# Attention stage: row-maximum subtraction split into 32-row matmuls for the unbiased layer, and a two-accumulator softmax denominator on GpSimd

A Trainium2 kernel in raw Bass, reviewed for correctness before it was run.

## The reference

~~~python
import numpy as np
import jax
import jax.numpy as jnp
def _softmax(x, axis=-1):
    return jax.nn.softmax(x, axis=axis)
def _gelu(x):
    return jax.nn.gelu(x, approximate=True)
def _silu(x):
    return jax.nn.silu(x)
def _sigmoid(x):
    return jax.nn.sigmoid(x)
def _layernorm(x, axis=-1, eps=1e-05):
    m = jnp.mean(x, axis=axis, keepdims=True)
    v = jnp.var(x, axis=axis, keepdims=True)
    return (x - m) / jnp.sqrt(v + eps)
def _scatter_add(tgt, idx, src, axis=0):
    return tgt.at[idx].add(src)
def _segment_sum(src, seg, n):
    return jax.ops.segment_sum(src, seg, n)
kernel_name = 'mk_recurrent_d2_jaxref_r8_68408b'
def setup_inputs(seed: int=0):
    np.random.seed(seed)
    _w = jnp.asarray
    def _L0_attn_setup():
        import jax, jax.numpy as jnp
        import numpy as np
        B, S, D_IN = (2, 256, 128)
        H, D_HEAD = (16, 64)
        key = jax.random.key(seed)
        k1, k2, k3 = jax.random.split(key, 3)
        x = jax.random.normal(k1, (B, S, D_IN), dtype=jnp.float32)
        kernel = jax.random.normal(k2, (3, H, D_IN, D_HEAD), dtype=jnp.float32) * np.float32(np.sqrt(2.0 / D_IN))
        WO = jax.random.normal(k3, (1, H * D_HEAD, D_IN), dtype=jnp.float32) * np.float32(np.sqrt(2.0 / (H * D_HEAD)))
        return {'x': x, 'kernel': kernel, 'WO': WO}
    _L0_attn_in = _L0_attn_setup()
    def _L0_ffn_setup():
        import jax, jax.numpy as jnp
        import numpy as np
        EMB = 128
        FF = 4 * EMB
        def _ternary(w):
            scale = jnp.maximum(jnp.mean(jnp.abs(w)), 1e-08)
            w_t = jnp.clip(jnp.round(w / scale), -1.0, 1.0)
            return w + jax.lax.stop_gradient(w_t - w)
        key = jax.random.key(seed)
        kx, k1, k2, kb1, kb2 = jax.random.split(key, 5)
        x = jax.random.normal(kx, (4, 256, EMB), dtype=jnp.float32)
        lim1 = 1.0 / np.sqrt(EMB)
        lim2 = 1.0 / np.sqrt(FF)
        W1 = jax.random.uniform(k1, (FF, EMB), jnp.float32, -lim1, lim1)
        b1 = jax.random.uniform(kb1, (FF,), jnp.float32, -lim1, lim1)
        W2 = jax.random.uniform(k2, (EMB, FF), jnp.float32, -lim2, lim2)
        b2 = jax.random.uniform(kb2, (EMB,), jnp.float32, -lim2, lim2)
        return {'x': x, 'W1': W1, 'b1': b1, 'W2': W2, 'b2': b2}
    _L0_ffn_in = _L0_ffn_setup()
    def _L1_attn_setup():
        import jax, jax.numpy as jnp
        import numpy as np
        B, S, D_MODEL, H, D = (2, 256, 128, 16, 64)
        SCALE = 1.0 / float(np.sqrt(D))
        def _rope(t, c, s):
            d2 = t.shape[-1] // 2
            t1, t2 = (t[..., :d2], t[..., d2:])
            return jnp.concatenate([t1 * c - t2 * s, t1 * s + t2 * c], axis=-1)
        key = jax.random.key(seed)
        ks = jax.random.split(key, 5)
        x = jax.random.normal(ks[0], (B, S, D_MODEL), jnp.float32)
        qkv_w = jax.random.normal(ks[1], (3 * H * D, D_MODEL), jnp.float32) * 0.02
        out_w = jax.random.normal(ks[2], (D_MODEL, H * D), jnp.float32) * 0.02
        bias_p = jax.random.uniform(ks[3], (H, 1, 1), jnp.float32) * 2.0
        bias_a = jax.random.uniform(ks[4], (H, 1, 1), jnp.float32)
        rope_freqs = 10000.0 ** (-jnp.arange(D // 2, dtype=jnp.float32) / (D // 2))
        return {'x': x, 'qkv_w': qkv_w, 'out_w': out_w, 'bias_p': bias_p, 'bias_a': bias_a, 'rope_freqs': rope_freqs}
    _L1_attn_in = _L1_attn_setup()
    def _L1_ffn_setup():
        import jax, jax.numpy as jnp
        import numpy as np
        B, S, D, F, E = (4, 256, 128, 512, 8)
        LN_EPS = 1e-05
        key = jax.random.key(seed)
        ks = jax.random.split(key, 6)
        sc = 0.02
        return {'x': jax.random.normal(ks[0], (B, S, D), dtype=jnp.float32), 'Wr': jax.random.normal(ks[1], (D, E), dtype=jnp.float32) * sc, 'br': jnp.zeros((E,), jnp.float32), 'ln_g': jnp.ones((D,), jnp.float32), 'ln_b': jnp.zeros((D,), jnp.float32), 'W1': jax.random.normal(ks[2], (E, D, F), dtype=jnp.float32) * sc, 'b1': jnp.zeros((E, F), jnp.float32), 'W2': jax.random.normal(ks[3], (E, F, D), dtype=jnp.float32) * sc, 'b2': jnp.zeros((E, D), jnp.float32)}
    _L1_ffn_in = _L1_ffn_setup()
    _d = {'L0_attn_x': _L0_attn_in['x'], 'L0_attn_kernel': _L0_attn_in['kernel'], 'L0_attn_WO': _L0_attn_in['WO'], 'L0_ffn_W1': _L0_ffn_in['W1'], 'L0_ffn_b1': _L0_ffn_in['b1'], 'L0_ffn_W2': _L0_ffn_in['W2'], 'L0_ffn_b2': _L0_ffn_in['b2'], 'L1_attn_qkv_w': _L1_attn_in['qkv_w'], 'L1_attn_out_w': _L1_attn_in['out_w'], 'L1_attn_bias_p': _L1_attn_in['bias_p'], 'L1_attn_bias_a': _L1_attn_in['bias_a'], 'L1_attn_rope_freqs': _L1_attn_in['rope_freqs'], 'L1_ffn_Wr': _L1_ffn_in['Wr'], 'L1_ffn_br': _L1_ffn_in['br'], 'L1_ffn_ln_g': _L1_ffn_in['ln_g'], 'L1_ffn_ln_b': _L1_ffn_in['ln_b'], 'L1_ffn_W1': _L1_ffn_in['W1'], 'L1_ffn_b1': _L1_ffn_in['b1'], 'L1_ffn_W2': _L1_ffn_in['W2'], 'L1_ffn_b2': _L1_ffn_in['b2']}
    _x0 = _d['L0_attn_x']
    _d['L0_attn_x'] = jax.random.normal(jax.random.fold_in(jax.random.key(seed), 1), (1, 2048, 128), dtype=_x0.dtype)
    del _x0
    return _d
def reference(L0_attn_x, L0_attn_kernel, L0_attn_WO, L0_ffn_W1, L0_ffn_b1, L0_ffn_W2, L0_ffn_b2, L1_attn_qkv_w, L1_attn_out_w, L1_attn_bias_p, L1_attn_bias_a, L1_attn_rope_freqs, L1_ffn_Wr, L1_ffn_br, L1_ffn_ln_g, L1_ffn_ln_b, L1_ffn_W1, L1_ffn_b1, L1_ffn_W2, L1_ffn_b2):
    def _L0_attn_ref(x, kernel, WO):
        import jax, jax.numpy as jnp
        import numpy as np
        B, S, D_IN = (2, 256, 128)
        H, D_HEAD = (16, 64)
        b, s, _ = x.shape
        h, d = (kernel.shape[1], kernel.shape[3])
        q = jnp.einsum('bsm,hmd->bhsd', x, kernel[0])
        k = jnp.einsum('bsm,hmd->bhsd', x, kernel[1])
        v = jnp.einsum('bsm,hmd->bhsd', x, kernel[2])
        scale = jnp.float32(1.0 / (d * d * h))
        scores = jnp.einsum('bhsd,bhtd->bhst', q, k) * scale
        attn = jax.nn.softmax(scores, axis=-1)
        out = jnp.einsum('bhst,bhtd->bhsd', attn, v)
        out = jnp.transpose(out, (0, 2, 3, 1)).reshape(b, s, d * h)
        out = jnp.einsum('bsf,fm->bsm', out, WO[0])
        return out
    def _L0_ffn_ref(x, W1, b1, W2, b2):
        import jax, jax.numpy as jnp
        import numpy as np
        EMB = 128
        FF = 4 * EMB
        def _ternary(w):
            scale = jnp.maximum(jnp.mean(jnp.abs(w)), 1e-08)
            w_t = jnp.clip(jnp.round(w / scale), -1.0, 1.0)
            return w + jax.lax.stop_gradient(w_t - w)
        h = jnp.einsum('bsd,fd->bsf', x, _ternary(W1)) + b1
        h = jax.nn.gelu(h, approximate=False)
        out = jnp.einsum('bsf,df->bsd', h, _ternary(W2)) + b2
        return out
    def _L1_attn_ref(x, qkv_w, out_w, bias_p, bias_a, rope_freqs):
        import jax, jax.numpy as jnp
        import numpy as np
        B, S, D_MODEL, H, D = (2, 256, 128, 16, 64)
        SCALE = 1.0 / float(np.sqrt(D))
        def _rope(t, c, s):
            d2 = t.shape[-1] // 2
            t1, t2 = (t[..., :d2], t[..., d2:])
            return jnp.concatenate([t1 * c - t2 * s, t1 * s + t2 * c], axis=-1)
        Bb, Ss, _ = x.shape
        qkv = (x @ qkv_w.T).reshape(Bb, Ss, 3, H, D)
        q = qkv[:, :, 0].transpose(0, 2, 1, 3)
        k = qkv[:, :, 1].transpose(0, 2, 1, 3)
        v = qkv[:, :, 2].transpose(0, 2, 1, 3)
        pos = jnp.arange(Ss, dtype=jnp.float32)
        ang = pos[:, None] * rope_freqs[None, :]
        c = jnp.cos(ang)[None, None]
        s = jnp.sin(ang)[None, None]
        q = _rope(q, c, s)
        k = _rope(k, c, s)
        scores = jnp.einsum('bhqd,bhkd->bhqk', q, k) * SCALE
        p = jnp.maximum(bias_p, 0.01)
        a = jnp.maximum(bias_a, 0.01)
        dist = jnp.abs(pos[None, :] - pos[:, None])
        kb = -p * jnp.log1p(a * dist)
        attn = jax.nn.softmax(scores + kb[None], axis=-1)
        out = jnp.einsum('bhqk,bhkd->bhqd', attn, v)
        out = out.transpose(0, 2, 1, 3).reshape(Bb, Ss, H * D)
        return out @ out_w.T
    def _L1_ffn_ref(x, Wr, br, ln_g, ln_b, W1, b1, W2, b2):
        import jax, jax.numpy as jnp
        import numpy as np
        B, S, D, F, E = (4, 256, 128, 512, 8)
        LN_EPS = 1e-05
        tokens_shape = x.shape[:-1]
        xt = x.reshape(-1, x.shape[-1])
        router_logits = xt @ Wr + br
        router_probs = jax.nn.softmax(router_logits, axis=-1)
        gates = jnp.max(router_probs, axis=-1, keepdims=True)
        idx = jnp.argmax(router_probs, axis=-1)
        onehot = jax.nn.one_hot(idx, E, dtype=xt.dtype)
        mu = jnp.mean(xt, axis=-1, keepdims=True)
        var = jnp.mean(jnp.square(xt - mu), axis=-1, keepdims=True)
        xn = (xt - mu) * jax.lax.rsqrt(var + LN_EPS) * ln_g + ln_b
        h = jnp.einsum('te,td,edf->tf', onehot, xn, W1) + b1[idx]
        h = jax.nn.relu(h)
        y = jnp.einsum('te,tf,efd->td', onehot, h, W2) + b2[idx]
        y = y * gates
        return y.reshape(tokens_shape + (y.shape[-1],))
    x = L0_attn_x
    xn = _layernorm(x, axis=-1)
    s = _L0_attn_ref(xn, L0_attn_kernel, L0_attn_WO)
    g = _silu(_L0_ffn_ref(xn, L0_ffn_W1, L0_ffn_b1, L0_ffn_W2, L0_ffn_b2))
    x = x + s * g
    xn = _layernorm(x, axis=-1)
    s = _L1_attn_ref(xn, L1_attn_qkv_w, L1_attn_out_w, L1_attn_bias_p, L1_attn_bias_a, L1_attn_rope_freqs)
    g = _silu(_L1_ffn_ref(xn, L1_ffn_Wr, L1_ffn_br, L1_ffn_ln_g, L1_ffn_ln_b, L1_ffn_W1, L1_ffn_b1, L1_ffn_W2, L1_ffn_b2))
    x = x + s * g
    return x
_drawn_inputs = setup_inputs
def setup_inputs(seed=0):
    import zlib
    import numpy as np
    out = dict(_drawn_inputs(seed))
    spreads = {'L1_ffn_br': (0.0, 0.8),
     'L1_ffn_ln_g': (1.0, 0.6),
     'L1_ffn_ln_b': (0.0, 0.8),
     'L1_ffn_b1': (0.0, 0.8),
     'L1_ffn_b2': (0.0, 0.8)}
    factors = {'L0_ffn_b1': 8.0,
     'L0_ffn_b2': 8.0,
     'L1_attn_qkv_w': 8.0,
     'L1_attn_out_w': 8.0,
     'L1_attn_bias_p': 8.0,
     'L1_attn_bias_a': 8.0,
     'L1_attn_rope_freqs': 8.0,
     'L1_ffn_Wr': 8.0,
     'L1_ffn_W1': 8.0,
     'L1_ffn_W2': 8.0}
    for name, (base, spread) in spreads.items():
        noise = np.random.default_rng([zlib.crc32(name.encode()), seed]).standard_normal(out[name].shape)
        drawn = base * np.exp(spread * noise) if base else spread * noise
        out[name] = jnp.asarray(drawn.astype(out[name].dtype))
    for name, factor in factors.items():
        out[name] = (out[name] * factor).astype(out[name].dtype)
    return out
~~~

## The kernel before

This version passed the check below.

Parts that the change does not touch are left out, as marked.

~~~python
import concourse.bass as bass
from concourse import mybir
from contextlib import ExitStack
F32 = mybir.dt.float32
F16 = mybir.dt.float16
BF16 = mybir.dt.bfloat16
ALU = mybir.AluOpType
ACT = mybir.ActivationFunctionType
AX = mybir.AxisListType
P = 128
D = 128
S = 2048
H = 16
DH = 64
NT = S // P
QC = 512
NC = S // QC
NCH = H * NC
NS = NT // 2
FF = 512
FT = FF // P
NE = 8
LN_EPS = 1e-05
PEAK_MIN = 1e-15
MAXROW = P
RING = 6
LAG = 2
ROUND = 12582912.0
LINE = 2 * S
SEGS = P // H
SEG = LINE // SEGS
BW = S - P + S - QC + QC
AHEAD = 2
NJ = 8
ROW_STEP, OUT_STEPS = 5, (3, 7)
class Memory:
    def __init__(self, nc, ctx):
        self.nc, self.ctx = nc, ctx
    def sb(self, name, shape, dt=F32):
        return self.ctx.enter_context(self.nc.sbuf_tensor(name, shape, dt))
    def ps(self, name, shape, dt=F32):
        return self.ctx.enter_context(self.nc.psum_tensor(name, shape, dt))
    def sem(self, name):
        return self.ctx.enter_context(self.nc.semaphore(name))
def flat(ap):
    return ap.rearrange("p a b -> p (a b)")
def constants_stage(nc, k, x):
    with ExitStack() as ctx:
        m = Memory(nc, ctx)
        zeroed, made, loaded = m.sem("c_zeroed"), m.sem("c_made"), m.sem("c_loaded")
        block = ctx.enter_context(nc.Block())
        @block.sync
        def _(sp):
            sp.dma_start(k.x[:, :, :], x.rearrange("a (t p) m -> p (a t) m", p=P)).then_inc(loaded, 16)
            sp.wait_ge(loaded, 16)
        @block.gpsimd
        def _(pool):
            nc.gpsimd.memset(k.ident[:, :], 0.0).then_inc(zeroed, 1)
            nc.gpsimd.memset(k.ones[:, :], 1.0)
            pool.wait_ge(zeroed, 1)
            nc.gpsimd.affine_select(out=k.ident[:, :], in_=k.ident[:, :], compare_op=ALU.not_equal, fill=1.0,
                                    base=0, pattern=[[-1, P]], channel_multiplier=1).then_inc(made, 1)
            pool.wait_ge(made, 1)
            nc.gpsimd.tensor_copy(k.ident16[:, :], k.ident[:, :])
def layernorm_stage(nc, k, tag, src, dst, dstT, affine=None):
    with ExitStack() as ctx:
# ... lines 67 to 75 left out
        def _(ve):
# ... lines 77 to 81 left out
            ve.wait_ge(mv_done, NT)
            nc.vector.tensor_scalar(std[:, :], mv[:, :, 1], LN_EPS, None, ALU.add).then_inc(var_done, 1)
            ve.wait_ge(std_done, 1)
            nc.vector.reciprocal(rstd[:, :], std[:, :]).then_inc(rstd_done, 1)
# ... lines 86 to 88 left out
            for t in range(NT):
# ... lines 90 to 93 left out
                else:
# ... lines 95 to 98 left out
                    ve.wait_ge(scaled, 2 * t + 2)
                    nc.vector.tensor_tensor(dst[:, t, :], dst[:, t, :], shift, ALU.add).then_inc(tile_done, 1)
        @block.tensor
        def _(pe):
# ... lines 103 to 113 left out
def ternary_ffn_stage(nc, k, t_in, gate, w0, w0_loaded):
    with ExitStack() as ctx:
# ... lines 116 to 118 left out
        NW = 3 * H * DH // P
        NG = (NW + H) // 4
# ... lines 121 to 149 left out
        def _(sp):
# ... lines 151 to 153 left out
            sp.dma_start(bias1[:, :], b1.rearrange("(j p) -> p j", p=P),
                         allow_slow_non_contiguous=True).then_inc(loaded, 16)
            sp.dma_start(bias2[:, :], b2.rearrange("(a d) -> a d", a=1)).then_inc(loaded, 16)
            for q in range(P // 32):
                sp.dma_start(freq[32 * q:32 * q + 32, :], t_in["L1_attn_rope_freqs"].rearrange("(d a) -> d a", a=1),
                             allow_slow_non_contiguous=True).then_inc(freq_loaded, 16)
            for dst, src in ((k.slope, t_in["L1_attn_bias_p"]), (k.rate, t_in["L1_attn_bias_a"])):
                sp.dma_start(dst[:, :], bass.AP(src.tensor, src.offset, [[1, H], [0, P // H], [1, 1]]),
                             allow_slow_non_contiguous=True).then_inc(slopes_loaded, 16)
            sp.dma_start(raw[:, :, :], Wqkv.rearrange("(t p) m -> p t m", p=P)).then_inc(raw_loaded, 16)
            for half in range(2):
                sp.dma_start(out2[:, :, half, :], Wo.rearrange("m (h d) -> m h d", h=H)).then_inc(out_loaded, 16)
        @block.gpsimd
        def _(pool):
            nc.gpsimd.iota(pos, pattern=[[1, S]], base=0, channel_multiplier=0).then_inc(positions, 1)
            nc.gpsimd.iota(placei[:, :], pattern=[[1, 1]], base=0, channel_multiplier=1).then_inc(positions, 1)
            nc.gpsimd.iota(linei[:, :], pattern=[[1, SEG]], base=-(S - 1), channel_multiplier=0).then_inc(positions, 1)
        @block.scalar
        def _(act):
# ... lines 173 to 175 left out
            for i in range(2):
                act.wait_ge(turned, i + 1)
                nc.scalar.activation(wT[:, i, :], ps[:, 1 + i, :], ACT.Copy).then_inc(copied, 1)
            for j in range(FT):
                for c in range(NC):
                    n = NC * j + c
                    act.wait_ge(up, n + 1)
                    nc.scalar.activation(hT[:, j, c * QC:(c + 1) * QC], ps[:, n % 4, :], ACT.Gelu,
                                         bias=bias1[:, j:j + 1]).then_inc(act_done, 1)
            act.wait_ge(lined, 1)
            nc.scalar.activation(k.line[:, :], k.line[:, :], ACT.Abs).then_inc(logged, 1)
# ... lines 187 to 189 left out
            for g in range(NG):
# ... lines 191 to 195 left out
                else:
                    dst = flat(k.wo1[:, n - NW:n - NW + 4, :])
                nc.scalar.activation(dst, ps[:, g % 4, :], ACT.Copy).then_inc(w_copied, 1)
            for i in range(2):
                act.wait_ge(reduced, i + 1)
# ... lines 201 to 205 left out
        def _(ve):
# ... lines 207 to 213 left out
            for i in range(2):
                link(nc.vector.reduce_sum(part[:, i:i + 1], mag[:, i, :], AX.X))
            ve.wait_ge(summed, 1)
            link(nc.vector.tensor_scalar(scale[:, :], ps[:, 0, 0:2], 1.0 / (FF * D), 1e-08, ALU.mult, ALU.max))
            link(nc.vector.tensor_scalar(above[:, :], scale[:, :], 0.5, None, ALU.mult))
            link(nc.vector.tensor_scalar(below[:, :], scale[:, :], -0.5, None, ALU.mult))
            for i in range(2):
# ... lines 221 to 223 left out
                link(nc.vector.tensor_tensor(t[:, i, :], t[:, i, :], w[:, i, :], ALU.subtract))
                nc.vector.tensor_tensor(t[:, i, :], t[:, i, :], w[:, i, :], ALU.add).then_inc(scaled, 1)
            ve.wait_ge(slopes_loaded, 32)
            link(nc.vector.tensor_scalar(k.rate[:, :], k.rate[:, :], 0.01, None, ALU.max))
# ... lines 228 to 235 left out
            link(nc.vector.tensor_copy(k.line[:, :], linei[:, :]))
            nc.vector.tensor_scalar(k.line[:, :], k.line[:, :], place[:, 0:1], None, ALU.add).then_inc(lined, 1)
            ve.wait_ge(w0_loaded, 80)
            peak_of_weights(nc, ve, link, w0, 3, hi[:, 0:3], lo[:, 0:3], k.amax[:, 0:3])
# ... lines 240 to 242 left out
            for i in range(2):
# ... lines 244 to 249 left out
                if i == 0:
                    link(nc.vector.tensor_scalar(r, r, HALF_PI, None, ALU.add))
                nc.vector.tensor_scalar(r, r, PI_INSIDE, -PI_INSIDE, ALU.min, ALU.max).then_inc(reduced, 1)
            ve.wait_ge(raw_loaded, 16)
            peak_of_weights(nc, ve, link, raw.rearrange("p (i t) m -> p i (t m)", i=3), 3, hi[:, 3:6], lo[:, 3:6],
                            k.amax[:, 3:6])
        @block.tensor
        def _(pe):
            pe.wait_ge(chain, 2)
            nc.tensor.matmul(ps[:, 0, 0:2], k.ones[:, 0:P], part[:, :], start=True, stop=True).then_inc(summed, 1)
            for i in range(2):
                pe.wait_ge(scaled, i + 1)
                for j in range(FT):
                    last = nc.tensor.transpose(ps[:, 1 + i, j * P:(j + 1) * P], t[:, i, j * P:(j + 1) * P],
                                               k.ident[:, :])
                last.then_inc(turned, 1)
            pe.wait_ge(copied, 2)
            for j in range(FT):
                for c in range(NC):
# ... lines 269 to 271 left out
                    nc.tensor.matmul(ps[:, n % 4, :], wT[:, 0, j * P:(j + 1) * P], k.xnT[:, c * QC:(c + 1) * QC],
                                     start=True, stop=True).then_inc(up, 1)
            pe.wait_ge(act_done, FT * NC)
            pe.wait_ge(raw_loaded, 16)
            pe.wait_ge(out_loaded, 32)
            for g in range(NG):
                if g >= 4:
                    pe.wait_ge(w_copied, g - 3)
                for q in range(4):
                    n = 4 * g + q
                    src = raw[:, n, :] if n < NW else out2[:, n - NW, :, :].rearrange("p a d -> p (a d)")
                    last = nc.tensor.transpose(ps[:, g % 4, q * P:(q + 1) * P], src, k.ident[:, :])
                last.then_inc(w_turned, 1)
            for q in range(NT):
                o = ps[:, 4 + q // 4, (q % 4) * P:(q % 4 + 1) * P]
# ... lines 287 to 290 left out
                if q % 4 == 3:
                    last.then_inc(down, 1)
def peak_of_weights(nc, ve, link, w, n, hi, lo, amax):
    for i in range(n):
# ... lines 295 to 307 left out
TWO_PI_PARTS = (6.28125, 2029.0 / 2**20, 2 * 3.141592653589793 - 6.28125 - 2029.0 / 2**20)
HALF_PI = 1.5707963267948966
PI_INSIDE = 3.1415925
def qkv_stage(nc, k, layer, w, rope=None):
    rotate = rope is not None
    with ExitStack() as ctx:
# ... lines 314 to 319 left out
        NB = 4
# ... lines 321 to 329 left out
        NV = NT
# ... lines 331 to 416 left out
        def _(act):
            for n in range(NV):
                act.wait_ge(job, n + 1)
                nc.scalar.activation(k.va[:, n, 0:512], ps[:, n % NB, 0:512], ACT.Copy).then_inc(high, 1)
            for j, (pr, i, half) in enumerate(pairs):
                n = NV + j
# ... lines 423 to 428 left out
                else:
                    act.wait_ge(job, n + 1)
                    src = ps[:, n % NB, :]
                nc.scalar.activation(oh[:, b, half * 1024:(half + 1) * 1024], src, ACT.Copy).then_inc(high, 1)
        @block.gpsimd
        def _(pool):
            if rotate:
                nc.gpsimd.tensor_copy(flat(k.wo[:, :, :]), flat(k.wo1[:, :, :]))
                for j in range(len(pairs)):
                    pool.wait_ge(prod, 2 * j + 2)
                    nc.gpsimd.tensor_tensor(t1[:, j % 3, :], t1[:, j % 3, :], t2[:, j % 3, :], ALU.add)\
                      .then_inc(rot, 1)
            else:
                pool.wait_ge(sloped, 1)
                nc.gpsimd.tensor_scalar(k.line[:, :], k.line[:, :], k.slope[:, 0:1], None, ALU.mult).then_inc(line_done, 1)
        @block.tensor
        def _(pe):
            if layer == 0:
                nc.tensor.transpose(ps[0:6, 0, 0:P], k.amax[:, :], k.ident[:, :]).then_inc(turned, 1)
                pe.wait_ge(scaled, 1)
                nc.tensor.matmul(ps[:, 1, 0:6], k.ones[0:6, 0:P], diag[:, :], start=True, stop=True).then_inc(peaked, 1)
                pe.wait_ge(wready, 1)
            for n in range(NV):
# ... lines 452 to 454 left out
                for c in range(2):
                    last = nc.tensor.matmul(ps[:, n % NB, c * 512:(c + 1) * 512], k.xnT[:, n * P:(n + 1) * P],
                                            w[:, 2, c * 512:(c + 1) * 512], start=True, stop=True)
                last.then_inc(job, 1)
            pe.wait_ge(wready, 2 if rotate else 3)
            for j, (pr, i, half) in enumerate(pairs):
                if rotate:
# ... lines 462 to 466 left out
                    for c in range(2):
                        q0 = half * 1024 + c * 512
                        for u, mat in enumerate((w, wsw)):
                            last = nc.tensor.matmul(ps[:, 2 * (j % 2) + u, c * 512:(c + 1) * 512],
                                                    mat[:, i, pr * P:(pr + 1) * P], k.xnT[:, q0:q0 + 512],
                                                    start=True, stop=True)
                    last.then_inc(job, 1)
                    continue
                n = NV + j
                pe.wait_ge(low, n - NB + 1)
                pe.wait_ge(high, n - NB + 1)
                for c in range(2):
                    q0 = half * 1024 + c * 512
                    last = nc.tensor.matmul(ps[:, n % NB, c * 512:(c + 1) * 512], w[:, i, pr * P:(pr + 1) * P],
                                            k.xnT[:, q0:q0 + 512], start=True, stop=True)
                last.then_inc(job, 1)
def attention_stage(nc, k, layer, bias=False):
    with ExitStack() as ctx:
        m = Memory(nc, ctx)
        g = f"a{layer}_"
        qh, ql = m.sb(g + "qh", [P, 2 * S], F16), m.sb(g + "ql", [P, 2 * S], F16)
        kh, kl = m.sb(g + "kh", [P, 2 * S], F16), m.sb(g + "kl", [P, 2 * S], F16)
        lower = m.sb(g + "lower", [P, P], F16)
        rows = m.sb(g + "rows", [P, 2, QC], F16)
        m4w = m.sb(g + "m4w", [P, 4, P], F16)
        mx, m4 = m.sb(g + "mx", [P, 4, 2]), m.sb(g + "m4", [P, 4])
        rs = m.sb(g + "rs", [P, 2, 2])
        total = m.sb(g + "total", [P, 2, 2 * QC])
        osb = m.sb(g + "osb", [P, QC])
        prob = k.room[:, :].rearrange("p (r w) -> p r w", r=RING)
        st = m.ps(g + "st", [P, 2, 2 * QC])
        jb = m.ps(g + "jb", [P, 2 * QC])
        ov = m.ps(g + "ov", [P, QC])
        xb = m.ps(g + "xb", [P, QC])
        if bias:
            tab = m.sb(g + "tab", [P, 2, BW])
            junk = m.sb(g + "junk", [P, 2 * QC], BF16)
        ones_set, loaded = m.sem(g + "ones_set"), m.sem(g + "loaded")
        max_ready, max_done = m.sem(g + "max_ready"), m.sem(g + "max_done")
        merged, m4_done = m.sem(g + "merged"), m.sem(g + "m4_done")
        row_ready, row_done = m.sem(g + "row_ready"), m.sem(g + "row_done")
        st_ready, exp_done, added = m.sem(g + "st_ready"), m.sem(g + "exp_done"), m.sem(g + "added")
        zeroed, summed, folded = m.sem(g + "zeroed"), m.sem(g + "summed"), m.sem(g + "folded")
        pv_done, ov_saved = m.sem(g + "pv_done"), m.sem(g + "ov_saved")
        proj_ready, proj_done, rs_done = m.sem(g + "proj_ready"), m.sem(g + "proj_done"), m.sem(g + "rs_done")
        st_read = added if bias else exp_done
        loads = 8 + (1 if bias else 0)
        pool_adds = NS - 1
        block = ctx.enter_context(nc.Block())
        def summed_by(step):
            n, s = divmod(step, NS)
            return pool_adds * n + min(max(1, s), pool_adds)
        @block.sync
        def _(sp):
            for h in range(H):
                if h >= 1:
                    sp.wait_ge(loaded, 16 * loads * h)
                if h >= 2:
                    sp.wait_ge(st_read, NS * NC * (h - 1))
                at = slice((h % 2) * S, (h % 2 + 1) * S)
                pr, half = h // 2, slice((h % 2) * DH, (h % 2 + 1) * DH)
                for low in (slice(0, DH), slice(DH, P)):
                    sp.dma_start(qh[low, at], k.qk_high[0, pr][half, :]).then_inc(loaded, 16)
                    sp.dma_start(kh[low, at], k.qk_high[1, pr][half, :]).then_inc(loaded, 16)
                    sp.dma_start(ql[low, at], k.qk_low[0, pr][half, :]).then_inc(loaded, 16)
                    sp.dma_start(kl[low, at], k.qk_low[1, pr][half, :]).then_inc(loaded, 16)
                if bias:
                    sp.dma_start(tab[:, h % 2, :], k.bias_rows(h)).then_inc(loaded, 16)
        @block.tensor
        def _(pe):
            def maxima(n, j):
# ... lines 538 to 543 left out
                k0 = base + (j % 2) * 2 * QC
                nc.tensor.matmul(jb[:, 0:QC], qh[0:DH, q0:q0 + P], kh[0:DH, k0:k0 + QC], start=True, stop=True)
                nc.tensor.matmul(jb[:, QC:2 * QC], qh[DH:P, q0:q0 + P], kh[DH:P, k0 + QC:k0 + 2 * QC],
                                 start=True, stop=True).then_inc(max_ready, 1)
            def row(n):
                pe.wait_ge(m4_done, n + 1)
                if n >= 2:
                    pe.wait_ge(proj_done, 2 * (n - 2) + 1)
                for t in range(4):
                    last = nc.tensor.matmul(xb[:, t * P:(t + 1) * P], m4w[:, t, :], k.ident16[:, :],
                                            start=True, stop=True)
                last.then_inc(row_ready, 1)
            def scores(n, s):
                step = NS * n + s
                base = (n // NC % 2) * S
                q0 = base + (n % NC) * QC
                if s == 0:
                    pe.wait_ge(row_done, n + 1)
                if step >= 2:
                    pe.wait_ge(st_read, step - 1)
                for r, (keys, queries) in enumerate(((kh, qh), (kh, ql), (kl, qh), (lower, rows))):
                    for t in range(2):
                        half = slice(t * DH, (t + 1) * DH)
                        k0 = base + (2 * s + t) * P
                        w = lower[half, :] if r == 3 else keys[half, k0:k0 + P]
                        x = rows[half, n % 2, :] if r == 3 else queries[half, q0:q0 + QC]
                        last = nc.tensor.matmul(st[:, step % 2, t * QC:(t + 1) * QC], w, x,
                                                start=(r == 0), stop=(r == 3))
                last.then_inc(st_ready, 1)
            def values(n, s):
                step = NS * n + s
                pe.wait_ge(exp_done, step + 1)
                if s == 0 and n >= 1:
                    pe.wait_ge(ov_saved, n)
                h = n // NC
                for t in range(2):
                    last = nc.tensor.matmul(ov[t * DH:(t + 1) * DH, :], k.va[:, 2 * s + t, h * DH:(h + 1) * DH],
                                            prob[:, step % RING, t * QC:(t + 1) * QC],
                                            start=(s == 0), stop=(s == NS - 1))
                last.then_inc(pv_done, 1)
            def project(n, e):
                if e == 0:
                    pe.wait_ge(ov_saved, n + 1)
                    pe.wait_ge(folded, n + 1)
                    pe.wait_ge(row_done, n + 1)
                    if n >= 1:
                        pe.wait_ge(proj_done, 2 * n)
                else:
                    pe.wait_ge(row_done, min(n + 3, NCH))
                    pe.wait_ge(proj_done, 2 * n + 1)
                for t in range(2):
                    q = (2 * e + t) * P
                    nc.tensor.matmul(xb[:, 2 * P + t:2 * P + t + 1], total[:, n % 2, q:q + P], k.ones[:, 0:1],
                                     start=(t == 0), stop=True, skip_group_check=True)
                for t in range(2):
                    q = (2 * e + t) * P
                    last = nc.tensor.matmul(xb[:, t * P:(t + 1) * P], osb[:, q:q + P], k.wo[:, n // NC, :],
                                            start=False, stop=True, skip_group_check=True)
                last.then_inc(proj_ready, 1)
            pe.wait_ge(ones_set, 2)
            for j in range(NJ):
                maxima(0, j)
            row(0)
            for j in range(NJ):
                maxima(1, j)
            def ahead(n, s):
                if n + AHEAD < NCH:
                    maxima(n + AHEAD, s)
            def between(n, s):
                if s == ROW_STEP and n + 1 < NCH:
                    row(n + 1)
                if s in OUT_STEPS and n >= 1:
                    project(n - 1, OUT_STEPS.index(s))
            if bias:
                scores(0, 0)
            for n in range(NCH):
                for s in range(NS):
                    step = NS * n + s
                    if bias:
                        if step + 1 < NCH * NS:
                            scores(*divmod(step + 1, NS))
                        ahead(n, s)
                        between(n, s)
                    elif s % 2 == 0:
                        ahead(n, s)
                        scores(n, s)
                        scores(n, s + 1)
                        ahead(n, s + 1)
                        between(n, s + 1)
                    if s % 2 == 0 and step >= LAG:
                        values(*divmod(step - LAG, NS))
                        values(*divmod(step - LAG + 1, NS))
            for s in range(NS - LAG, NS):
                values(NCH - 1, s)
            for e in range(2):
                project(NCH - 1, e)
        @block.scalar
        def _(act):
            def divide_maxima(n):
                act.wait_ge(merged, n + 1)
                if n >= 1:
                    act.wait_ge(row_ready, n)
                nc.scalar.activation(m4w[:, :, 0:DH + 1:DH], m4[:, :].unsqueeze(2).broadcast_to([P, 4, 2]), ACT.Copy,
                                     scale=1.0 / MAXROW).then_inc(m4_done, 1)
            def row(n):
                act.wait_ge(row_ready, n + 1)
                nc.scalar.activation(rows[:, n % 2, :], xb[:, :], ACT.Copy).then_inc(row_done, 1)
            def exponent(n, s):
                step = NS * n + s
                r = step % RING
                if bias:
                    act.wait_ge(added, step + 1)
                    nc.scalar.activation(prob[:, r, :], prob[:, r, :], ACT.Exp, scale=k.sscale[:, layer:layer + 1])\
                       .then_inc(exp_done, 1)
                else:
                    act.wait_ge(st_ready, step + 1)
                    if step >= RING:
                        act.wait_ge(pv_done, step - RING + 1)
                        act.wait_ge(summed, summed_by(step - RING))
                    nc.scalar.activation(prob[:, r, :], st[:, step % 2, :], ACT.Exp, scale=k.sscale[:, layer:layer + 1])\
                       .then_inc(exp_done, 1)
            def copy_out(n):
                act.wait_ge(pv_done, NS * (n + 1))
                if n >= 1:
                    act.wait_ge(proj_ready, 2 * n)
                nc.scalar.activation(osb[:, :], ov[:, :], ACT.Copy).then_inc(ov_saved, 1)
            act.wait_ge(ones_set, 2)
            divide_maxima(0)
            row(0)
            for n in range(NCH):
                for s in range(NS):
                    exponent(n, s)
                    if s == (0 if bias else 1) and n >= 1:
                        copy_out(n - 1)
                    if s == 2 and n + 1 < NCH:
                        divide_maxima(n + 1)
                    if s == ROW_STEP and n + 1 < NCH:
                        row(n + 1)
            copy_out(NCH - 1)
        @block.vector
        def _(ve):
            def maxima(n, j):
                ve.wait_ge(max_ready, NJ * n + j + 1)
                if bias:
                    c0 = 2 * QC + (n % NC) * QC + (j // 2) * P - (j % 2) * 2 * QC
                    nc.vector.tensor_tensor_reduce(
                        out=junk[:, :], in0=jb[:, :], in1=tab[:, n // NC % 2, c0:c0 + 2 * QC][:, ::-1], scale=1.0,
                        scalar=-3.0e38, op0=ALU.add, op1=ALU.max, accum_out=mx[:, j // 2, j % 2:j % 2 + 1])\
                      .then_inc(max_done, 1)
                else:
                    nc.vector.reduce_max(mx[:, j // 2, j % 2:j % 2 + 1], jb[:, :], AX.X).then_inc(max_done, 1)
            def merge(n):
                ve.wait_ge(max_done, NJ * n + NJ)
                if n >= 1:
                    ve.wait_ge(m4_done, n)
                nc.vector.tensor_reduce(m4[:, :], mx[:, :, :], AX.X, ALU.max).then_inc(merged, 1)
                ve.wait_ge(merged, n + 1)
            def add_bias(n, s):
                step = NS * n + s
                ve.wait_ge(st_ready, step + 1)
                if step >= RING:
                    ve.wait_ge(pv_done, step - RING + 1)
                    ve.wait_ge(summed, summed_by(step - RING))
                c0 = S - QC + 2 * s * P - (n % NC) * QC
                first = tab[:, n // NC % 2, c0:c0 + QC]
                window = bass.AP(first.tensor, first.offset, [first.ap[0], [P, 2], [1, QC]])
                p = prob[:, step % RING, :].rearrange("p (t q) -> p t q", t=2)
                x = st[:, step % 2, :].rearrange("p (t q) -> p t q", t=2)
                nc.vector.tensor_tensor(p[:, :, ::-1], x[:, :, ::-1], window, ALU.add).then_inc(added, 1)
            def invert(n, e):
                ve.wait_ge(proj_ready, 2 * n + e + 1)
                nc.vector.reciprocal(rs[:, e, :], xb[:, 2 * P:2 * P + 2]).then_inc(rs_done, 1)
            def accumulate(n, e):
                ve.wait_ge(rs_done, 2 * n + e + 1)
                for t in range(2):
                    a = k.acc[:, (n % NC) * 4 + 2 * e + t, :]
                    last = nc.vector.scalar_tensor_tensor(a, xb[:, t * P:(t + 1) * P], rs[:, e, t:t + 1], a,
                                                          ALU.mult, ALU.add)
                last.then_inc(proj_done, 1)
            ve.wait_ge(ones_set, 2)
            for j in range(NJ):
                maxima(0, j)
            merge(0)
            for j in range(NJ):
                maxima(1, j)
            for n in range(NCH):
                if n + 1 < NCH:
                    merge(n + 1)
                for s in range(NS):
                    if bias:
                        add_bias(n, s)
                    if n + AHEAD < NCH:
                        maxima(n + AHEAD, s)
                    if s in OUT_STEPS and n >= 1:
                        invert(n - 1, OUT_STEPS.index(s))
                        accumulate(n - 1, OUT_STEPS.index(s))
            for e in range(2):
                invert(NCH - 1, e)
                accumulate(NCH - 1, e)
        @block.gpsimd
        def _(pool):
            pieces = (flat(m4w[:, :, :]), lower[:, :], flat(k.acc[:, :, :]))
            for piece in pieces:
                nc.gpsimd.memset(piece, 0.0).then_inc(zeroed, 1)
            pool.wait_ge(zeroed, len(pieces))
            nc.gpsimd.memset(lower[0:1, :], -float(MAXROW)).then_inc(ones_set, 1)
            nc.gpsimd.memset(lower[DH:DH + 1, :], -float(MAXROW)).then_inc(ones_set, 1)
            for n in range(NCH):
                t = total[:, n % 2, :]
                if n >= 2:
                    pool.wait_ge(proj_ready, 2 * (n - 1))
                for s in range(1, pool_adds + 1):
                    step = NS * n + s
                    pool.wait_ge(exp_done, step + 1)
                    first = prob[:, (step - 1) % RING, :] if s == 1 else t
                    if s >= 2:
                        pool.wait_ge(summed, pool_adds * n + s - 1)
                    nc.gpsimd.tensor_tensor(t, first, prob[:, step % RING, :], ALU.add).then_inc(summed, 1)
                pool.wait_ge(summed, pool_adds * (n + 1))
                nc.gpsimd.tensor_tensor(t[:, 0:QC], t[:, 0:QC], t[:, QC:2 * QC], ALU.add).then_inc(folded, 1)
def combine_stage(nc, k, layer, gate, out=None):
    with ExitStack() as ctx:
        m = Memory(nc, ctx)
        prod, summed, stored = m.sem(f"m{layer}_prod"), m.sem(f"m{layer}_sum"), m.sem(f"m{layer}_stored")
        block = ctx.enter_context(nc.Block())
        @block.vector
        def _(ve):
            for t in range(NT):
                nc.vector.tensor_tensor(k.acc[:, t, :], k.acc[:, t, :], gate[:, t, :], ALU.mult).then_inc(prod, 1)
            for t in range(NT):
                ve.wait_ge(prod, t + 1)
                nc.vector.tensor_tensor(k.x[:, t, :], k.x[:, t, :], k.acc[:, t, :], ALU.add).then_inc(summed, 1)
        if out is not None:
            @block.sync
            def _(sp):
                o = out.rearrange("a (t p) m -> p (a t) m", p=P)
                for q in range(4):
                    sp.wait_ge(summed, 4 * q + 4)
                    sp.dma_start(o[:, 4 * q:4 * q + 4, :], k.x[:, 4 * q:4 * q + 4, :]).then_inc(stored, 16)
                sp.wait_ge(stored, 64)
def experts_stage(nc, k, t):
    with ExitStack() as outer:
# ... lines 786 to 804 left out
        expert_products_stage(nc, k, t, nT, onehot, oneT, oneT16, prob, w1, w2, weights_loaded)
def router_stage(nc, k, t, onehot, oneT, oneT16, prob, start_loads):
    with ExitStack() as ctx:
        m = Memory(nc, ctx)
# ... lines 809 to 823 left out
        @block.gpsimd
        def _(pool):
            nc.gpsimd.iota(ranki[:, :, :], pattern=[[0, NT], [-1, NE]], base=NE, channel_multiplier=0)\
              .then_inc(counted, 1)
        @block.tensor
        def _(pe):
            pe.wait_ge(loaded, 32)
            for q in range(NT):
                nc.tensor.matmul(ps[:, q, :], k.xnT[:, q * P:(q + 1) * P], wr[:, :], start=(q == 0), stop=False,
                                 skip_group_check=True)
                last = nc.tensor.matmul(ps[:, q, :], k.ones[0:1, 0:P], br[:, :], start=False, stop=True,
                                        skip_group_check=True)
            last.then_inc(made, 1)
            pe.wait_ge(chosen, 1)
            for q in range(NT):
                last = nc.tensor.transpose(tp[:, q // 4, (q % 4) * P:(q % 4 + 1) * P], onehot[:, q, :], k.ident[:, :])
            last.then_inc(turned, 1)
        @block.vector
        def _(ve):
# ... lines 843 to 864 left out
        def _(act):
# ... lines 866 to 868 left out
            for c in range(4):
                nc.scalar.activation(oneT[:, c * 512:(c + 1) * 512], tp[:, c, :], ACT.Copy).then_inc(copied, 1)
                nc.scalar.activation(oneT16[:, c * 512:(c + 1) * 512], tp[:, c, :], ACT.Copy).then_inc(copied, 1)
def expert_products_stage(nc, k, t, nT, onehot, oneT, oneT16, prob, w1, w2, weights_loaded):
    with ExitStack() as ctx:
        m = Memory(nc, ctx)
# ... lines 875 to 893 left out
        def _(pe):
            pe.wait_ge(picked, 1)
            def masks(c):
                for e in range(NE):
# ... lines 898 to 900 left out
                    nc.tensor.matmul(mk[:, n % 2, :], pick[:, e, :], oneT16[:, c * QC:(c + 1) * QC],
                                     start=True, stop=True).then_inc(spread, 1)
            masks(0)
            pe.wait_ge(loaded, 32)
            pe.wait_ge(weights_loaded, 16 * (1 + FT))
            for c in range(NC):
                pe.wait_ge(maskd, NE * (c + 1))
                for j in range(FT):
# ... lines 909 to 913 left out
                    for e in range(NE):
                        last = nc.tensor.matmul(up[:, n % 2, :], w1[:, e, j * P:(j + 1) * P], masked[:, c % 2, e, :],
                                                start=False, stop=(e == NE - 1))
                    last.then_inc(up_done, 1)
                if c + 1 < NC:
                    masks(c + 1)
                pe.wait_ge(relu_done, FT * (c + 1))
                for q in range(4):
# ... lines 922 to 925 left out
                    for half in range(2):
                        for j in range(FT):
                            last = nc.tensor.matmul(
                                dn[:, half, :], hT[:, c % 2, j, q * P:(q + 1) * P],
                                w2[:, j, 4 * half:4 * half + 4, :].rearrange("p e d -> p (e d)"),
                                start=(j == 0), stop=(j == FT - 1))
                    last.then_inc(dn_done, 1)
        @block.vector
        def _(ve):
# ... lines 935 to 965 left out
        def _(act):
# ... lines 967 to 973 left out
            for n in range(NT):
                act.wait_ge(sum_done, n + 1)
                nc.scalar.activation(k.gate[:, n, :], y[:, n, :], ACT.Silu, scale=prob[:, n:n + 1]).then_inc(gated, 1)
class Shared:
    pass
def build(nc, t, out):
    with ExitStack() as ctx:
# ... lines 981 to 995 left out
        k.qk_high = nc.dram_tensor("qk_high", (2, H // 2, P, S), F16, kind="Internal").ap()
        k.qk_low = nc.dram_tensor("qk_low", (2, H // 2, P, S), F16, kind="Internal").ap()
        k.bias_line = nc.dram_tensor("bias_line", (H, LINE), F32, kind="Internal").ap()
# ... lines 999 to 1002 left out
        with (nc.sbuf_tensor("w1", [P, 3, H * DH], F32) as w1, nc.sbuf_tensor("wo1", [P, H, D], F32) as wo1,
              nc.sbuf_tensor("rope", [P, 2, S], F32) as table):
            k.w1, k.wo1, k.table = w1, wo1, table
            with nc.sbuf_tensor("w0", [P, 3, H * DH], F32) as w, nc.semaphore("w0_loaded") as w_loaded:
# ... lines 1007 to 1018 left out
_INS = ['L0_attn_x', 'L0_attn_kernel', 'L0_attn_WO', 'L0_ffn_W1', 'L0_ffn_b1', 'L0_ffn_W2', 'L0_ffn_b2',
        'L1_attn_qkv_w', 'L1_attn_out_w', 'L1_attn_bias_p', 'L1_attn_bias_a', 'L1_attn_rope_freqs',
        'L1_ffn_Wr', 'L1_ffn_br', 'L1_ffn_ln_g', 'L1_ffn_ln_b', 'L1_ffn_W1', 'L1_ffn_b1', 'L1_ffn_W2', 'L1_ffn_b2']
def kernel(**inputs):
# ... lines 1023 to 1028 left out
    for name in _INS:
        a = _np.ascontiguousarray(inputs[name])
        arrays[f"in_{name}"] = a
        args[name] = nc.dram_tensor(f"in_{name}", a.shape, _mybir.dt.from_np(a.dtype), kind="ExternalInput").ap()
    out = nc.dram_tensor("out_0", (1, S, D), F32, kind="ExternalOutput").ap()
# ... lines 1034 to 1037 left out
~~~

## The change

In the layer without a bias table, the row maximum is no longer subtracted by a 64-row matmul in every key step. Four 32-row matmuls per pair of steps now do it, each in its own quarter of the PE array and its own PSUM bank, so that they can overlap. The denominator sum on GpSimd alternates between two accumulators, so consecutive adds do not wait for each other. The accumulators are merged at the end of the chunk, and the folded result goes to a separate single-buffered `total`.

~~~diff
--- before.py
+++ after.py
@@ -32,8 +32,9 @@
 BW = S - P + S - QC + QC
 AHEAD = 2
 NJ = 8
 ROW_STEP, OUT_STEPS = 5, (3, 7)
+LOWERED = (4, 2)
 class Memory:
     def __init__(self, nc, ctx):
         self.nc, self.ctx = nc, ctx
     def sb(self, name, shape, dt=F32):
@@ -490,9 +491,9 @@
         rows = m.sb(g + "rows", [P, 2, QC], F16)
         m4w = m.sb(g + "m4w", [P, 4, P], F16)
         mx, m4 = m.sb(g + "mx", [P, 4, 2]), m.sb(g + "m4", [P, 4])
         rs = m.sb(g + "rs", [P, 2, 2])
-        total = m.sb(g + "total", [P, 2, 2 * QC])
+        sums, total = m.sb(g + "sums", [P, 2, 2 * QC]), m.sb(g + "total", [P, QC])
         osb = m.sb(g + "osb", [P, QC])
         prob = k.room[:, :].rearrange("p (r w) -> p r w", r=RING)
         st = m.ps(g + "st", [P, 2, 2 * QC])
         jb = m.ps(g + "jb", [P, 2 * QC])
@@ -514,9 +515,9 @@
         pool_adds = NS - 1
         block = ctx.enter_context(nc.Block())
         def summed_by(step):
             n, s = divmod(step, NS)
-            return pool_adds * n + min(max(1, s), pool_adds)
+            return pool_adds * n + (1, 1, 2, 2, 3, 4, 5, 6)[s]
         @block.sync
         def _(sp):
             for h in range(H):
                 if h >= 1:
@@ -560,17 +561,26 @@
                 if s == 0:
                     pe.wait_ge(row_done, n + 1)
                 if step >= 2:
                     pe.wait_ge(st_read, step - 1)
-                for r, (keys, queries) in enumerate(((kh, qh), (kh, ql), (kl, qh), (lower, rows))):
+                rounds = ((kh, qh), (kh, ql), (kl, qh)) + (((lower, rows),) if bias else ())
+                for r, (keys, queries) in enumerate(rounds):
                     for t in range(2):
                         half = slice(t * DH, (t + 1) * DH)
                         k0 = base + (2 * s + t) * P
                         w = lower[half, :] if r == 3 else keys[half, k0:k0 + P]
                         x = rows[half, n % 2, :] if r == 3 else queries[half, q0:q0 + QC]
                         last = nc.tensor.matmul(st[:, step % 2, t * QC:(t + 1) * QC], w, x,
                                                 start=(r == 0), stop=(r == 3))
-                last.then_inc(st_ready, 1)
+                if bias:
+                    last.then_inc(st_ready, 1)
+            def subtract_maxima(n, s):
+                for i in range(2):
+                    for t in range(2):
+                        quarter = slice((2 * t + i) * 32, (2 * t + i + 1) * 32)
+                        last = nc.tensor.matmul(st[:, (NS * n + s + i) % 2, t * QC:(t + 1) * QC], lower[quarter, :],
+                                                rows[quarter, n % 2, :], start=False, stop=True)
+                    last.then_inc(st_ready, 1)
             def values(n, s):
                 step = NS * n + s
                 pe.wait_ge(exp_done, step + 1)
                 if s == 0 and n >= 1:
@@ -592,16 +602,16 @@
                     pe.wait_ge(row_done, min(n + 3, NCH))
                     pe.wait_ge(proj_done, 2 * n + 1)
                 for t in range(2):
                     q = (2 * e + t) * P
-                    nc.tensor.matmul(xb[:, 2 * P + t:2 * P + t + 1], total[:, n % 2, q:q + P], k.ones[:, 0:1],
+                    nc.tensor.matmul(xb[:, 2 * P + t:2 * P + t + 1], total[:, q:q + P], k.ones[:, 0:1],
                                      start=(t == 0), stop=True, skip_group_check=True)
                 for t in range(2):
                     q = (2 * e + t) * P
                     last = nc.tensor.matmul(xb[:, t * P:(t + 1) * P], osb[:, q:q + P], k.wo[:, n // NC, :],
                                             start=False, stop=True, skip_group_check=True)
                 last.then_inc(proj_ready, 1)
-            pe.wait_ge(ones_set, 2)
+            pe.wait_ge(ones_set, LOWERED[layer])
             for j in range(NJ):
                 maxima(0, j)
             row(0)
             for j in range(NJ):
@@ -627,8 +637,9 @@
                     elif s % 2 == 0:
                         ahead(n, s)
                         scores(n, s)
                         scores(n, s + 1)
+                        subtract_maxima(n, s)
                         ahead(n, s + 1)
                         between(n, s + 1)
                     if s % 2 == 0 and step >= LAG:
                         values(*divmod(step - LAG, NS))
@@ -642,9 +653,9 @@
             def divide_maxima(n):
                 act.wait_ge(merged, n + 1)
                 if n >= 1:
                     act.wait_ge(row_ready, n)
-                nc.scalar.activation(m4w[:, :, 0:DH + 1:DH], m4[:, :].unsqueeze(2).broadcast_to([P, 4, 2]), ACT.Copy,
+                nc.scalar.activation(m4w[:, :, ::32], m4[:, :].unsqueeze(2).broadcast_to([P, 4, 4]), ACT.Copy,
                                      scale=1.0 / MAXROW).then_inc(m4_done, 1)
             def row(n):
                 act.wait_ge(row_ready, n + 1)
                 nc.scalar.activation(rows[:, n % 2, :], xb[:, :], ACT.Copy).then_inc(row_done, 1)
@@ -666,9 +677,9 @@
                 act.wait_ge(pv_done, NS * (n + 1))
                 if n >= 1:
                     act.wait_ge(proj_ready, 2 * n)
                 nc.scalar.activation(osb[:, :], ov[:, :], ACT.Copy).then_inc(ov_saved, 1)
-            act.wait_ge(ones_set, 2)
+            act.wait_ge(ones_set, LOWERED[layer])
             divide_maxima(0)
             row(0)
             for n in range(NCH):
                 for s in range(NS):
@@ -719,9 +730,9 @@
                     a = k.acc[:, (n % NC) * 4 + 2 * e + t, :]
                     last = nc.vector.scalar_tensor_tensor(a, xb[:, t * P:(t + 1) * P], rs[:, e, t:t + 1], a,
                                                           ALU.mult, ALU.add)
                 last.then_inc(proj_done, 1)
-            ve.wait_ge(ones_set, 2)
+            ve.wait_ge(ones_set, LOWERED[layer])
             for j in range(NJ):
                 maxima(0, j)
             merge(0)
             for j in range(NJ):
@@ -745,23 +756,26 @@
             pieces = (flat(m4w[:, :, :]), lower[:, :], flat(k.acc[:, :, :]))
             for piece in pieces:
                 nc.gpsimd.memset(piece, 0.0).then_inc(zeroed, 1)
             pool.wait_ge(zeroed, len(pieces))
-            nc.gpsimd.memset(lower[0:1, :], -float(MAXROW)).then_inc(ones_set, 1)
-            nc.gpsimd.memset(lower[DH:DH + 1, :], -float(MAXROW)).then_inc(ones_set, 1)
+            for u in range(LOWERED[layer]):
+                nc.gpsimd.memset(lower[u * P // LOWERED[layer]:u * P // LOWERED[layer] + 1, :], -float(MAXROW))\
+                  .then_inc(ones_set, 1)
             for n in range(NCH):
-                t = total[:, n % 2, :]
-                if n >= 2:
-                    pool.wait_ge(proj_ready, 2 * (n - 1))
-                for s in range(1, pool_adds + 1):
+                for i, s in enumerate((1, 3, 4, 5, 6, 7)):
                     step = NS * n + s
+                    a = sums[:, i % 2, :]
                     pool.wait_ge(exp_done, step + 1)
-                    first = prob[:, (step - 1) % RING, :] if s == 1 else t
-                    if s >= 2:
-                        pool.wait_ge(summed, pool_adds * n + s - 1)
-                    nc.gpsimd.tensor_tensor(t, first, prob[:, step % RING, :], ALU.add).then_inc(summed, 1)
+                    if i >= 2:
+                        pool.wait_ge(summed, pool_adds * n + i - 1)
+                    first = a if i >= 2 else prob[:, (step - 1) % RING, :]
+                    nc.gpsimd.tensor_tensor(a, first, prob[:, step % RING, :], ALU.add).then_inc(summed, 1)
+                pool.wait_ge(summed, pool_adds * n + 6)
+                nc.gpsimd.tensor_tensor(sums[:, 0, :], sums[:, 0, :], sums[:, 1, :], ALU.add).then_inc(summed, 1)
                 pool.wait_ge(summed, pool_adds * (n + 1))
-                nc.gpsimd.tensor_tensor(t[:, 0:QC], t[:, 0:QC], t[:, QC:2 * QC], ALU.add).then_inc(folded, 1)
+                if n >= 1:
+                    pool.wait_ge(proj_ready, 2 * n)
+                nc.gpsimd.tensor_tensor(total[:, :], sums[:, 0, 0:QC], sums[:, 0, QC:2 * QC], ALU.add).then_inc(folded, 1)
 def combine_stage(nc, k, layer, gate, out=None):
     with ExitStack() as ctx:
         m = Memory(nc, ctx)
         prod, summed, stored = m.sem(f"m{layer}_prod"), m.sem(f"m{layer}_sum"), m.sem(f"m{layer}_stored")
~~~

## The check

The check is the build for the chip, then a run in the instruction-level simulator with its race detector on. The run must end, and the outputs must be finite and agree with the reference within bounds. The ways it can end:

A. it passes
B. a data race: two accesses to the same memory (SBUF, PSUM or DRAM) that nothing orders, a PSUM bank conflict among them
C. a semaphore race: a wait that different increments can meet, or an increment or clear that is not ordered with a wait and can change what the wait sees
D. deadlock or hang: instructions wait on each other for ever, whether the build finds the cycle, the simulator stops, or the run times out
E. NaN or inf turns up in an output or on the way
F. wrong values: finite, but they differ from the reference by more than the check allows
G. a read of memory that was never written or still holds another tile's data, or an access out of bounds
H. the build refuses the kernel: no space, an operand or instruction that the hardware rules do not allow, or a check of the builder such as low-precision accumulation
I. the chip stops the program with an error

## The review, before the run

**GpSimd sums, the riskiest part.** Each chunk makes six adds plus one merge, so seven increments of `summed`, which matches `pool_adds = NS - 1`.
- Add i reads what add i-2 wrote and waits for `pool_adds * n + i - 1`, which is that add's count.
- The merge waits for `7n + 6` and the fold for `7(n + 1)`.
- The table `(1, 1, 2, 2, 3, 4, 5, 6)[s]` names the add that consumes slot s: steps 0 and 1 by add 1, steps 2 and 3 by add 2, then one each. The ring of six is released correctly in both layers.

**Reuse of `sums`.**
- `sums[:, 1]` is safe. Its last reader is the merge, and the fold waited for that merge before the next chunk begins.
- `sums[:, 0]` is weaker. The fold of chunk n-1 reads it, and the first add of chunk n overwrites it.
- Between the two stands only `pool.wait_ge(exp_done, step + 1)`. Exp (n,1) depends on `summed_by` of step (n-1,3), not on `folded`, so only GpSimd program order separates read from write.
- Both instructions are elementwise on the same partitions. By the GPSIMD Engine Reference in the Trainium skill, a core finishes its share of one instruction before starting the next, so the bytes are safe on the chip.
- The risk is a detector that wants a semaphore even for a same-engine write after read. `merge` does carry such a wait (`ve.wait_ge(merged, n + 1)`), while the old double-buffered `total` did not need one.

**`total`, now single.** The fold of chunk n waits for `proj_ready` of 2n, so both projections of chunk n-1 have read it. `project(n-1, 1)` is issued at s = 7 of chunk n and needs exp (n,5) at the latest. That exp needs `summed` of 7(n-1)+6, already given. No cycle. In the biased layer, `scores(n+1, 0)` precedes this projection and needs `added` of (n,6), which needs 7n+1. Also free.

**`st` banks and `st_ready`.**
- With three rounds, `stop=(r == 3)` is never true, so four groups stay open in four different banks. The subtraction closes each with `start=False, stop=True` on the same columns and all 128 partitions.
- Increment i follows the write of t = 1 for step s+i, and matmuls complete in order, so the count of step + 1 still holds.
- Each bank sees only rows of its own half: t = 0 uses quarters 0 and 1, t = 1 uses 2 and 3. Different row halves therefore never meet in one bank.

**Order of the pair.** `scores(n, s+1)` now precedes `st_ready` of step s. It waits for exp s-1, whose `st_ready` came with the previous pair. `copy_out` needs `values(n-1, 7)`, issued in pair 0. `divide_maxima` and `row` need only earlier work. No deadlock.

**`rows`, `lower`, `m4w`.**
- `m4w[:, :, ::32]` puts the maximum in rows 0, 32, 64 and 96; the rest is memset to zero.
- `lower` has -128 in the same four rows for layer 0, and in 0 and 64 for layer 1, so the 64-row product of layer 1 still counts the maximum once.
- All quarters carry the same f16 value, so softmax is unaffected by its rounding.
- `rows[n % 2]` is rewritten only after a PE `row` that follows all its readers.
- `ones_set` gets 4 or 2 increments and every wait asks for `LOWERED[layer]`.

**Build.** Operands start at partition 96 with K = 32. The skill's TensorE page lists row tiles at 0/32/64/96, but a builder rule could still object. SBUF grows by 2 KiB per partition. PSUM stays at eight banks.

**Numerics.** Only the fp32 addition order changes.

Least trusted: the overwrite of `sums[:, 0, :]` behind the fold.

A 47%, B 33%, C 1%, D 2%, E 1%, F 3%, G 1%, H 11%, I 1%.

Forecast: A.

## The result

The version failed with a data race.

~~~text
RaceCondition: Single-core race (core 0)
WRITE(a0_sums) without proper synchronization with prior op READ(a0_sums) which is Pool instruction #29, but this WRITE is only synchronized with Pool instructions through #28.
Prior Instruction I-14947 :  PL TensorTensor wait:S[a0_summed]>=7 out=[dt.float32@a0_total_set:[[512, 128], [1, 512]]] in=[dt.float32@a0_sums_set:[[2048, 128], [1, 512]], dt.float32@a0_sums_set+512:[[2048, 128], [1, 512]]] op=AluOpType.add  update:S[a0_folded]++1
Current Instruction I-14949 :  PL TensorTensor wait:S[a0_exp_done]>=10 out=[dt.float32@a0_sums_set:[[2048, 128], [1, 1024]]] in=[dt.float32@room_set+2048:[[6144, 128], [1, 1024]], dt.float32@room_set+3072:[[6144, 128], [1, 1024]]] op=AluOpType.add  update:S[a0_summed]++1
~~~

## The repair

A later version passed the same check. Against the failing version:

~~~diff
--- before.py
+++ after.py
@@ -757,30 +757,33 @@
             for piece in pieces:
                 nc.gpsimd.memset(piece, 0.0).then_inc(zeroed, 1)
             pool.wait_ge(zeroed, len(pieces))
             for u in range(LOWERED[layer]):
                 nc.gpsimd.memset(lower[u * P // LOWERED[layer]:u * P // LOWERED[layer] + 1, :], -float(MAXROW))\
                   .then_inc(ones_set, 1)
             for n in range(NCH):
                 for i, s in enumerate((1, 3, 4, 5, 6, 7)):
                     step = NS * n + s
-                    a = sums[:, i % 2, :]
+                    a = sums[:, (n + i) % 2, :]
                     pool.wait_ge(exp_done, step + 1)
                     if i >= 2:
                         pool.wait_ge(summed, pool_adds * n + i - 1)
+                    if i == 1 and n >= 1:
+                        pool.wait_ge(folded, n)
                     first = a if i >= 2 else prob[:, (step - 1) % RING, :]
                     nc.gpsimd.tensor_tensor(a, first, prob[:, step % RING, :], ALU.add).then_inc(summed, 1)
                 pool.wait_ge(summed, pool_adds * n + 6)
-                nc.gpsimd.tensor_tensor(sums[:, 0, :], sums[:, 0, :], sums[:, 1, :], ALU.add).then_inc(summed, 1)
+                a = sums[:, n % 2, :]
+                nc.gpsimd.tensor_tensor(a, a, sums[:, (n + 1) % 2, :], ALU.add).then_inc(summed, 1)
                 pool.wait_ge(summed, pool_adds * (n + 1))
                 if n >= 1:
                     pool.wait_ge(proj_ready, 2 * n)
-                nc.gpsimd.tensor_tensor(total[:, :], sums[:, 0, 0:QC], sums[:, 0, QC:2 * QC], ALU.add).then_inc(folded, 1)
+                nc.gpsimd.tensor_tensor(total[:, :], a[:, 0:QC], a[:, QC:2 * QC], ALU.add).then_inc(folded, 1)
 def combine_stage(nc, k, layer, gate, out=None):
     with ExitStack() as ctx:
         m = Memory(nc, ctx)
         prod, summed, stored = m.sem(f"m{layer}_prod"), m.sem(f"m{layer}_sum"), m.sem(f"m{layer}_stored")
         block = ctx.enter_context(nc.Block())
         @block.vector
         def _(ve):
             for t in range(NT):
                 nc.vector.tensor_tensor(k.acc[:, t, :], k.acc[:, t, :], gate[:, t, :], ALU.mult).then_inc(prod, 1)
~~~

## Which parts matter

Each of these was run through the same check:

- only the part of the repair at lines 766 to 766 (from `a = sums[:, i % 2, :]`) of the failing version: failed with a data race, as before
- only the part of the repair at lines 770 to 770 (from `first = a if i >= 2 else prob[:, (step - 1) % RING, :]`) of the failing version: failed with a data race, as before
- only the part of the repair at lines 773 to 773 (from `nc.gpsimd.tensor_tensor(sums[:, 0, :], sums[:, 0, :], sums[:, 1, :], A`) of the failing version: failed with a data race, as before
- only the part of the repair at lines 777 to 777 (from `nc.gpsimd.tensor_tensor(total[:, :], sums[:, 0, 0:QC], sums[:, 0, QC:2`) of the failing version: failed with a data race, as before
- the repair without its part at lines 766 to 766 (from `a = sums[:, i % 2, :]`) of the failing version: failed with a data race, as before
- the repair without its part at lines 770 to 770 (from `first = a if i >= 2 else prob[:, (step - 1) % RING, :]`) of the failing version: failed with a data race, as before

## Why

The fault is in the new GpSimd loop. The first add of a chunk overwrites `sums[:, 0, :]` while the fold of the previous chunk, which reads those bytes, has no semaphore ordering it before that add.

**The two instructions in the message.**
- The prior read waits for `a0_summed` >= 7, writes `a0_total` and updates `a0_folded`. That is the fold of chunk 0, since `pool_adds * (n + 1)` is 7 at n = 0.
- The write waits for `a0_exp_done` >= 10. In chunk 1 the i = 0 add has s = 1, so step = 9 and step + 1 = 10. It writes `a = sums[:, i % 2, :]`, which is accumulator 0.

**What GpSimd knows at that write.** The fold waited for the seventh increment of `summed`, which is the merge's. This fits "only synchronized with Pool instructions through #28", the fold being #29.

The `exp_done` wait adds nothing about the fold. Exp (1,1) waits for `summed_by(3)`, which is 2. On the tensor engine, `folded` is first waited for in `project(0, 0)`, issued by `between(1, 3)`. That comes after the scores of steps (1,0) to (1,3). So program order alone stood between read and overwrite, and the detector does not accept that.

**Why the version before passed.** `total` had two buffers. At the top of chunk n >= 2, `pool.wait_ge(proj_ready, 2 * (n - 1))` ordered the fold of chunk n-2 first, because `project` waits for `folded`. The change moves a `proj_ready` wait below the adds, where it protects `total` but comes after the accumulators have been overwritten.

**The repair.**
- `a = sums[:, (n + i) % 2, :]` sends the first add of a chunk to the accumulator the previous fold did not read. Its last reader is the previous merge, which the previous fold already waited for.
- `pool.wait_ge(folded, n)` at i = 1 orders the previous fold before its accumulator is overwritten.
- The merge and the fold follow the alternation through `a = sums[:, n % 2, :]`.

The runs show that the rotation (line 766) and the wait (inserted at line 770) are each needed in this repair and each insufficient alone.
- With the wait alone, or with the repair less the rotation, the i = 0 add still overwrites accumulator 0 before the wait at i = 1.
- With the rotation alone, or with the repair less the wait, the i = 1 add of chunk 1 overwrites accumulator 0. Its `exp_done` >= 12 still precedes `project(0, 0)` in the chain, so the fold is still not ordered.

The parts at 773 and 777 each failed alone. The repair without either was not run. By the code they keep the result in the accumulator the fold reads. If both kept `sums[:, 0, :]`, the i = 0 add of chunk 2 would again overwrite what the fold of chunk 1 read (not run).

This is a real ordering, not a silenced check. The 32-row subtraction, `lower`, `m4w` and `LOWERED` have no part in it: the repair leaves them alone and passes. A plain `folded` wait before the i = 0 add, with no rotation, should also order the accesses (not run).

## On a chip

Probably only the checker objects. The GPSIMD Engine Reference in the Trainium skill says that a core starts the next instruction only after its share of the one before, and fold and add are elementwise on the same partitions, so each core would read its bytes before overwriting them. No chip run is shown.

## The review in hindsight

The review found the exact place, calling "the overwrite of `sums[:, 0, :]` behind the fold" the least trusted, and gave B 33%, but forecast A. It showed that only program order separates the accesses and named the detector as the risk, but weighed that risk below the chip's behaviour, although the check runs a race detector.

The step that went wrong is "while the old double-buffered `total` did not need one". That was assumed. The old loop had `pool.wait_ge(proj_ready, 2 * (n - 1))` before the first add of each chunk from n = 2, and `project` has `pe.wait_ge(folded, n + 1)`. At chunk n those two lines ordered the fold of chunk n-2 before its buffer was rewritten, so the passing version did have a semaphore path.

The review's other example points the same way. `ve.wait_ge(merged, n + 1)` stands on the vector engine between the read of `mx` in `merge` and the later `maxima` that rewrite it, which is a same-engine write after read. Together with the diff's move of the `proj_ready` wait below the adds, this should have put B first.

The counts of `summed`, the `summed_by` table and the subtraction held up.

## What to carry to other kernels

Under this race detector, overwriting a buffer that an earlier instruction of the same engine (here GpSimd) reads needed a semaphore path from that read or an explicit drain, even though program order probably makes these bytes safe on the chip. When a change drops a buffer or moves a wait, list every overwrite the old wait covered, directly or through another engine, and find the wait that covers each one now. Rotating buffers may only shift the unordered overwrite to a later write: here rotation alone and the wait alone both still raced.
